# A change to a kernel

A Trainium2 kernel in raw Bass. Each change is traced through the code before it is run; then its result is given, and at the end why.

## The inputs

From the reference program:

~~~python
kernel_name = 'mk_flamingo_gated_d4_seqx_r8_f17b95'
~~~

The reference program's inputs, by name, type and shape:

~~~text
x: float32 [16, 64, 128]
ctx_1024: float32 [16, 64, 128]
mask_BxS_ff1: float32 [16, 64]
mask_BxS2_ik0: int32 [16, 64]
g_xattn: float32 [4]
g_ffn: float32 [4]
L0_ffn_gate_w: float32 [8, 128]
L0_ffn_gate_b: float32 [8]
L0_ffn_w1: float32 [8, 128, 512]
L0_ffn_b1: float32 [8, 512]
L0_ffn_w2: float32 [8, 512, 128]
L0_ffn_b2: float32 [8, 128]
L1_xattn_wq: float32 [128, 128]
L1_xattn_bq: float32 [128]
L1_xattn_wk: float32 [128, 128]
L1_xattn_bk: float32 [128]
L1_xattn_wv: float32 [128, 128]
L1_xattn_bv: float32 [128]
L1_xattn_wo: float32 [128, 128]
L1_xattn_bo: float32 [128]
L1_ffn_Wg: float32 [8, 128]
L1_ffn_W1: float32 [8, 352, 128]
L1_ffn_W2: float32 [8, 128, 352]
L1_ffn_W3: float32 [8, 352, 128]
L2_xattn_Ws: float32 [128, 128]
L2_xattn_W: float32 [128, 128]
L2_xattn_w: float32 [128, 1]
L2_xattn_b: float32 [1, 128]
L2_xattn_Wcw: float32 [1, 128]
L2_xattn_bcw: float32 [1]
L2_xattn_Wcb: float32 [1, 128]
L2_xattn_bcb: float32 [1]
L2_ffn_Wg: float32 [16, 128]
L2_ffn_W1: float32 [16, 128, 128]
L2_ffn_b1: float32 [16, 128]
L2_ffn_W2: float32 [16, 128, 128]
L2_ffn_b2: float32 [16, 128]
L2_ffn_W3: float32 [16, 128, 128]
L2_ffn_b3: float32 [16, 128]
L3_xattn_W_q: float32 [128, 128]
L3_xattn_W_k: float32 [128, 128]
L3_xattn_W_v: float32 [128, 128]
L3_xattn_W_o: float32 [128, 128]
L3_ffn_shared_up: float32 [1, 128, 512]
L3_ffn_shared_down: float32 [1, 512, 128]
L3_ffn_routed_up: float32 [8, 128, 512]
L3_ffn_routed_down: float32 [8, 512, 128]
L3_ffn_router_w: float32 [128, 8]
~~~

## The kernel

This version passes the check below. Parts that the changes do not touch are left out, as marked.

~~~python
import itertools
from contextlib import ExitStack
import numpy as np
import concourse.bass as bass
from concourse import mybir
F32 = mybir.dt.float32
F32R = mybir.dt.float32r
BF16 = mybir.dt.bfloat16
I32 = mybir.dt.int32
ACT = mybir.ActivationFunctionType
ALU = mybir.AluOpType
AX = mybir.AxisListType.X
P = 128
B, S = 16, 64
T = B * S
TILES = T // P
HALF = T // 2
HT = TILES // 2
HEADS, HD = 16, 8
PAIRS = B // 2
EPS = 1e-5
# ... lines 22 to 43 stand in the diff
    "p_attn1": {"rope": (4, S), "hmask": (4,), "rmask": (2,), "abias": (7,), "attn1": (6, P), "wg0": (8,), "gb0": (8,), "mb0": (8, 5)},
    "p_rest": {"attn3": (6, P), "wg1": (8,), "wg2": (16,), "before": (4, 4), "wg3": (8,), "l2w": (2, P), "l2pad": (63,), "l2uv": (2,), "l2b": (3,),
               "perm": (P,), "mb2": (16, 2), "mb2out": (P,)},
    "p_bf16": {"ident16": (P,), "warm": (4 * P,)},
# ... lines 48 to 51 left out
def flamingo(nc, a, out):
    ctx = ExitStack()
    with ctx:
# ... lines 55 to 60 left out
        n_hi = sb("n_hi", [P, T], F32R)
        n_lo = sb("n_lo", [P, T], F32R)
# ... lines 63 to 72 left out
        work = sb("work", [P, 12 * T])
# ... lines 74 to 77 left out
        h_act = sb("h_act", [P, 2, T])
        h_hi = sb("h_hi", [P, 2, T], F32R)
        h_lo = sb("h_lo", [P, 2, T], F32R)
# ... lines 81 to 83 left out
        for name, fields in PACKS.items():
            total = sum(int(np.prod(shape)) for shape in fields.values())
            tile = sb(name, [P, total], BF16 if name == "p_bf16" else F32)
            at_col = 0
            for field, shape in fields.items():
                size = int(np.prod(shape))
# ... lines 90 to 93 left out
        ident, cen_w, tg = packed["ident"], packed["cen"], packed["gates"]
# ... lines 95 to 110 left out
        gT = sb("gT", [16, T])
# ... lines 112 to 116 left out
        ps = ctx.enter_context(nc.psum_tensor("ps", [P, 8, 512], F32))
# ... lines 118 to 122 left out
        SCB = (2, 0)
        DOTS = (6, 5)
# ... lines 125 to 128 left out
        VBANK = (6, 0)
        pairs = work[:, 0:12 * T].rearrange("p (r c) -> p r c", r=6)
        g_all = work[:, 4 * T:12 * T].rearrange("p (e t) -> p e t", e=8)
# ... lines 132 to 138 stand in the diff
            return w[:, (e % 8) * 2 * P:(e % 8 + 1) * 2 * P]
        def down2(e):
            at_col = STAGE * 2 * P + (e % 8) * P
            return w_f32[:, at_col:at_col + P]
# ... lines 143 to 148 left out
        ln = {k: sem(f"ln_{k}") for k in ("mean", "xc", "sq", "var", "eps", "rstd", "bc", "n", "hi", "lo")}
        pre = {k: sem(f"pre_{k}") for k in ("kv", "scan", "proj", "k", "v", "vcp", "txt", "txtcp", "uv", "uvcp", "uv_dram", "uv_in", "wo")}
        at = {k: sem(f"at_{k}") for k in ("q", "qT", "q_rows_lo", "q_rows_hi", "kexp", "sc", "max", "sub", "exp", "tr", "trcp", "pv", "ao", "aot", "aocp", "proj")}
        x2 = {k: sem(f"x2_{k}") for k in ("feat", "fb", "sumA", "sumB", "tanh", "dot", "soft", "exp", "wb", "tw", "d", "bc")}
        once = {k: sem(f"rt_{k}") for k in ("logit", "cur", "e", "w", "gtr", "gT", "rows")}
        mo = [{k: sem(f"m{m.layer}_{k}") for k in ["hid", "act", "h_used", "whu", "wlu", "wlu_first"] + ["mul"] * m.gated
              + (["scaled", "sel"] if m.layer == 2 else ["hi", "lo", "whd", "wld", "wld_first", "gate", "acc"]) + ["xn"] * (m.layer == 3)} for m in MOES]
        w_in = [[sem(f"w{m.layer}_in{u}") for u in range(m.slots if m.layer != 2 else 0)] for m in MOES]
        w2_up_in, w2_down_in = [sem(f"w2_up_in{u}") for u in range(STAGE)], [sem(f"w2_down_in{u}") for u in range(8)]
        g_in = [sem(f"g_in{e}") for e in range(8)]
# ... lines 159 to 165 left out
                ins.then_inc(s, 1)
                eng.wait_ge(s, count[0])
            return link
# ... lines 169 to 178 stand in the diff
            if e < first:
                eng.wait_ge(s[f"wl{part}_first"], e + 1)
            else:
# ... lines 182 to 187 stand in the diff
            return (pairs[:, g % 6].rearrange("p (f s) -> p f s", s=S), bcast(features[:, f:f + 32], 2, S), bcast(txt[:, b * S:(b + 1) * S], 1, 32))
        block = ctx.enter_context(nc.Block())
        @block.sync
        def _(sp):
            sp.dma_start(x[:, :], a["xT"]).then_inc(in_x, 16)
            sp.dma_start(packed["p_first"][:, :], a["p_first"]).then_inc(in_pack["p_first"], 16)
            sp.dma_start(ctxT[:, :], a["ctxT"]).then_inc(in_ctx, 16)
            sp.dma_start(packed["p_attn1"][:, :], a["p_attn1"]).then_inc(in_pack["p_attn1"], 16)
            sp.dma_start(packed["p_rest"][:, :], a["p_rest"]).then_inc(in_pack["p_rest"], 16)
            def load(m, e):
# ... lines 198 to 201 left out
                dst = w_f32[:, u * m.width:(u + 1) * m.width]
                src = a[f"w{m.layer}"][bass.ds(e, 1)].rearrange("e p w -> (e p) w")
                sp.dma_start(dst, src).then_inc(w_in[m.layer][u], 16)
            def load_up2(e):
                m = MOES[2]
                if e >= STAGE:
                    low_ready(sp, m, e - STAGE, "u")
                src = a["w2"][bass.ds(e, 1), :, 0:m.up].rearrange("e p w -> (e p) w")
                sp.dma_start(up2_f32(e), src).then_inc(w2_up_in[e % STAGE], 16)
# ... lines 211 to 222 stand in the diff
                    last = MOES[m.layer - 1]
                    low_ready(sp, last, last.experts - 1, "u")
                    if m.layer != 3:
                        low_ready(sp, last, last.experts - 1, "d")
                if m.layer == 2:
                    for e in range(STAGE):
                        load_up2(e)
                    for e in range(8):
                        load_down2(e)
                    for e in range(STAGE, 12):
                        load_up2(e)
# ... lines 234 to 247 stand in the diff
                        sp.wait_ge(mo[2]["h_used"], last.total)
                    load(m, e)
                if m.layer == 0:
                    sp.dma_start(packed["p_bf16"][:, :].bitcast(mybir.dt.uint16), a["p_bf16"]).then_inc(in_pack["p_bf16"], 16)
                    sp.dma_start(qmask[:, :], a["mask_rows"]).then_inc(in_pack["mask"], 16)
                for e in range(m.slots, 2 * m.slots):
                    load(m, e)
                if m.layer == 0:
                    sp.wait_ge(pre["uvcp"], 1)
                    sp.dma_start(uv_rows, uv_line[:, :]).then_inc(pre["uv_dram"], 16)
                    sp.wait_ge(pre["uv_dram"], 16)
                    for r in range(2):
                        line = bcast(uv_rows[r].rearrange("(b s) -> b s", s=S), 1, 2)
                        for q in range(4):
                            sp.dma_start(uv[32 * q:32 * q + 32, r], line).then_inc(pre["uv_in"], 16)
                sp.wait_ge(once["gT"], m.layer + 1)
                sp.dma_start(g_rows[m.layer], gT[0:m.routed, :]).then_inc(once["rows"], 16)
                sp.wait_ge(once["rows"], 16 * (m.layer + 1))
# ... lines 266 to 269 left out
            for t in range(2):
                sp.wait_ge(x_done[t], 8)
                sp.dma_start(out[:, half(t)], x[:, half(t)]).then_inc(s_out, 16)
            sp.wait_ge(s_out, 32)
        @block.tensor
        def _(pe):
# ... lines 276 to 282 left out
            def norm_var(j, t):
                pe.wait_ge(ln["sq"], 2 * j + t + 1)
                for i in range(HT):
                    c = t * HT + i
                    mm = pe.matmul(ps[:, 2 + t, i:i + 1], sq[:, c * P:(c + 1) * P], var_w[:, :], start=True, stop=True)
                mm.then_inc(ln["var"], 1)
            def norm_spread(j, t):
                pe.wait_ge(ln["rstd"], 2 * j + t + 1)
                for i in range(HT):
                    c = t * HT + i
                    mm = pe.matmul(ps[:, 4 + t, i * P:(i + 1) * P], rstd[:, c:c + 1].broadcast_to([P, P]), ident, start=True, stop=True)
                mm.then_inc(ln["bc"], 1)
            def logits(m, t):
                E = m.routed
                pe.wait_ge(ln["n"], 2 * (2 * m.layer + 1) + t + 1)
                for c in range(t * HT, (t + 1) * HT):
                    mm = pe.matmul(ps[:, 6, c * E:(c + 1) * E], n[:, c * P:(c + 1) * P], wg[m.layer], start=True, stop=True)
                mm.then_inc(once["logit"], 1)
# ... lines 301 to 329 left out
            def prepare_values(i, q, part=None):
# ... lines 331 to 333 left out
                for b in range(4 * q + 2 * (part or 0), 4 * q + (2 if part == 0 else 4)):
                    for h2 in range(2):
                        mm = pe.matmul(ps[h2 * S:(h2 + 1) * S, VBANK[i] + q % 2, (b % 4) * P:(b % 4 + 1) * P],
# ... lines 337 to 342 left out
            def prepare_weighted():
                pe.wait_ge(in_pack["p_rest"], 16)
                for t in range(2):
                    mm = pe.matmul(ps[0:2, 4 + t], l2uvpad, ctxT[:, half(t)], start=True, stop=True)
                mm.then_inc(pre["uv"], 1)
            def attention(i):
# ... lines 349 to 359 left out
                def scores(p):
# ... lines 361 to 366 left out
                    for low in range(2):
                        cols = slice(256 * low, 256 * low + 256)
                        for top in range(2):
                            rows = slice(64 * top, 64 * top + 64)
                            for b in range(2):
                                c = p * P + b * S
                                mm = pe.matmul(ps[b * S:(b + 1) * S, SCB[p % 2] + top, cols], q_rows[rows, low, c:c + S],
                                               kexp[rows, 2 * p + b], start=True, stop=True)
                    mm.then_inc(at["sc"], 1)
                def turn(p):
# ... lines 377 to 380 left out
                    for hp in range(8):
                        if hp % 4 == 0 and g:
                            pe.wait_ge(at["trcp"], 2 * g - 1 + hp // 4)
                        mm = pe.transpose(ps[:, 4 + hp // 4, (hp % 4) * P:(hp % 4 + 1) * P],
# ... lines 385 to 387 left out
                def values(p):
# ... lines 389 to 391 left out
                    for hp in range(8):
                        if hp % 4 == 0:
                            pe.wait_ge(at["trcp"], 2 * g + 1 + hp // 4)
                        for b in range(2):
                            mm = pe.matmul(ps[b * S:(b + 1) * S, 6, hp * 18:(hp + 1) * 18],
# ... lines 397 to 432 left out
            def pair_sums():
# ... lines 434 to 437 left out
                for g in range(2 * B):
# ... lines 439 to 451 left out
                    for q in range(4):
                        mm = pe.matmul(ps[32 * q:32 * q + 32, DOTS[g // B]], l2pad[:, 31 - g:63 - g],
                                       pairs[:, g % 6, q * 512:(q + 1) * 512], start=(g % B == 0), stop=(g % B == B - 1))
                    mm.then_inc(x2["dot"], 1)
                norm_var(5, 0)
                keep_busy(8, 3)
                norm_spread(5, 0)
                keep_busy(4, 3)
                for r in range(2):
# ... lines 461 to 467 stand in the diff
                def products(dst, e, lo, size, rows, hi, low, first=True, last=True):
                    passes = [(w_hi, hi), (w_hi, low), (w_lo, hi)]
                    for c, (wt, mv) in enumerate(passes):
                        for i in range(len(dst)):
                            mm = pe.matmul(dst[i], wap(wt, e, lo, size, rows), mv[i],
# ... lines 473 to 534 stand in the diff
                    for c in range(TILES):
                        mm = pe.transpose(ps[0:E, 6 + c // HT, (c % HT) * P:(c % HT + 1) * P], w[:, c], ident)
                    mm.then_inc(once["gtr"], 1)
                def out_bias():
# ... lines 539 to 548 stand in the diff
                    pe.wait_ge(ln["lo"], 2 * L + 1)
                    up(0)
                logits(m, 1)
                if L == 0:
                    prepare_weighted()
# ... lines 554 to 575 stand in the diff
            pe.wait_ge(in_pack["p_first"], 16)
            pe.wait_ge(consts, 1)
            norm(0)
# ... lines 579 to 600 left out
        def _(act):
# ... lines 602 to 604 left out
            def norm_copy(j, t):
                act.copy(xc[:, half(t)], ps[:, t]).then_inc(ln["xc"], 1)
            def norm_high(j, t):
                act.wait_ge(ln["n"], 2 * j + t + 1)
                act.copy(n_hi[:, half(t)], n[:, half(t)]).then_inc(ln["hi"], 1)
# ... lines 610 to 621 left out
                    norm_high(j, t)
            def split_hi_up(m, e):
                s, u = mo[m.layer], e % m.slots
# ... lines 625 to 647 stand in the diff
                        split_hi_down(m, e)
            def prepare_text():
                act.activation(exp_table[:, :], minus_half[:, 0:1], ACT.Exp)
                for t in range(2):
                    act.wait_ge(pre["txt"], t + 1)
                    act.copy(txt[:, half(t)], ps[:, 6 + t]).then_inc(pre["txtcp"], 1)
            def attention(i):
# ... lines 655 to 665 left out
                for p in range(PAIRS):
# ... lines 667 to 672 left out
                    for hh in range(2):
# ... lines 674 to 676 left out
                        act.copy(p_tr[:, p % 2, half(hh)], ps[:, 4 + hh]).then_inc(at["trcp"], 1)
# ... lines 678 to 690 left out
            def pair_sums():
                for t in range(2):
                    act.wait_ge(x2["feat"], t + 1)
                    act.copy(xc[:, half(t)], ps[:, FEAT[t]]).then_inc(x2["fb"], 1)
# ... lines 695 to 707 left out
                for e in range(STAGE, STAGE + 2):
                    split_hi_up(MOES[2], e)
                softmax_exp(1)
                for e in range(STAGE + 2, 8):
                    split_hi_up(MOES[2], e)
# ... lines 713 to 719 stand in the diff
                else:
# ... lines 721 to 749 stand in the diff
                    src = h_part[step % 4][0:size]
                    act.copy(h_hi[0:size, (step % 4) // 2, half(step % 2)], src).then_inc(s["hi"], 1)
# ... lines 752 to 762 stand in the diff
                        if step == 11:
                            copy_gates()
                        if step % 2 and 8 <= (step + 9) // 2 < m.experts:
                            split_hi_up(m, (step + 9) // 2)
                elif m.gated:
                    for step in range(m.total + 1):
                        if step < m.total:
                            hidden(step)
                        if step >= 1:
# ... lines 772 to 785 stand in the diff
            act.activation(diag[:, :], ctxT[:, :], ACT.Square).then_inc(pre["kv"], 1)
            norm(0)
            first_weights(MOES[0])
            norm(1)
            act.wait_ge(pre["uv"], 1)
            act.copy(uv_line[:, :], ps[0:2, 4:6].rearrange("p a c -> p (a c)")).then_inc(pre["uvcp"], 1)
# ... lines 792 to 809 left out
        def _(dve):
            link = linker(dve, dve_link)
            def norm_eps(j, t):
                dve.wait_ge(ln["var"], 2 * j + t + 1)
                dve.tensor_scalar(var_eps[:, t * HT:(t + 1) * HT], ps[:, 2 + t, 0:HT], EPS, None, ALU.add).then_inc(ln["eps"], 1)
            def norm_out(j, t):
                dve.wait_ge(ln["bc"], 2 * j + t + 1)
                dve.wait_ge(ln["xc"], 2 * j + t + 1)
                dve.tensor_tensor(n[:, half(t)], xc[:, half(t)], ps[:, 4 + t], ALU.mult).then_inc(ln["n"], 1)
            def norm_low(j, t):
                dve.wait_ge(ln["hi"], 2 * (j // 2) + t + 1)
                dve.tensor_tensor(n_lo[:, half(t)], n[:, half(t)], n_hi[:, half(t)].bitcast(F32), ALU.subtract).then_inc(ln["lo"], 1)
            def norm(j, between=None):
                for step in (norm_eps, norm_out) + (norm_low,) * (j % 2):
                    if between and step is norm_out:
                        between()
# ... lines 826 to 834 stand in the diff
            def rotate(dst, t, banks, tab, bias):
                v = dst[:, half(t)].rearrange("p (b s) -> p b s", s=S)
                tmp = ps[:, banks + 1].rearrange("p (b s) -> p b s", s=S)
                b0 = abias[:, bias:bias + 1] if bias is not None else 0.0
                b1 = abias[:, bias + 1:bias + 2] if bias is not None else 0.0
                dve.scalar_tensor_tensor(v, ps[:, banks].rearrange("p (b s) -> p b s", s=S), b0, bcast(rope[:, tab], 1, 8), ALU.add, ALU.mult)
# ... lines 841 to 845 left out
            def prepare_values(i, q):
# ... lines 847 to 850 left out
                for h2 in range(2):
                    rows = slice(64 * h2, 64 * h2 + 64)
                    src = ps[rows, VBANK[i] + q % 2].rearrange("p (b h c d) -> p (b h) c d", b=4, h=8, c=2)[:, :, h2]
                    dst = vblk[i][rows, 4 * q:4 * q + 4].rearrange("p b h (c d) -> p (b h) c d", c=2)[:, :, h2, 0:8]
                    ins = dve.tensor_copy(dst, src)
                ins.then_inc(pre["vcp"], 1)
            def attention(i):
                base = PAIRS * i
                for t in range(2):
# ... lines 860 to 862 left out
                    dve.tensor_scalar(q_rows[:, 0, half(t)], qT[:, half(t)], rmask[:, 0:1], None, ALU.mult).then_inc(at["q_rows_lo"], 1)
                def soft(p):
# ... lines 865 to 871 left out
                    dve.tensor_tensor(s_sub[:, p % 2].rearrange("p (h k) -> p h k", k=S), sc, bcast(mx[:, p % 2], 2, S),
                                      ALU.subtract).then_inc(at["sub"], 1)
                def output(p):
# ... lines 875 to 880 left out
                    dve.tensor_tensor(ao[:, p % 2].rearrange("p (h d) -> p h d", d=HD), o[:, :, 0:HD], bcast(rsum[:, p % 2], 2, HD),
                                      ALU.mult).then_inc(at["ao"], 1)
# ... lines 883 to 978 left out
            def route(m, between=lambda: None):
                E = m.routed
# ... lines 981 to 993 left out
                    link(dve.tensor_tensor(same, same, bcast(packed["before"], 1, TILES), ALU.mult))
# ... lines 995 to 1003 left out
            def weigh_chosen(m, between=lambda: None):
                s, L, E = mo[m.layer], m.layer, m.routed
                e, w, chosen = (route_view(k, E) for k in ("e", "w", "chosen"))
                dve.wait_ge(once["e"], m.layer + 1)
                total, inv = rt_m[:, 0, 0:TILES], rt_m[:, 1, 0:TILES]
# ... lines 1009 to 1014 left out
                dve.tensor_tensor(w, w, bcast(inv, 2, E), ALU.mult).then_inc(once["w"], 1)
            def split_lo(m, e, part):
                s, o = mo[m.layer], (e % m.slots) * m.width
                if m.layer == 2:
                    dve.wait_ge(s["whu"], e + 1)
                    dve.tensor_tensor(up2(w_lo, e), up2_f32(e), up2(w_hi, e).bitcast(F32), ALU.subtract).then_inc(s["wlu"], 1)
                    return
                c0, c1 = (0, m.up) if part == "u" else (m.up, m.width)
                dve.wait_ge(s[f"wh{part}"], e + 1)
                dve.tensor_tensor(w_lo[:, o + c0:o + c1], w_f32[:, o + c0:o + c1], w_hi[:, o + c0:o + c1].bitcast(F32),
# ... lines 1025 to 1069 stand in the diff
                        dve.wait_ge(s["acc"], e)
                    dve.tensor_tensor(x[:, :], x[:, :], y_g[:, e % 2], ALU.add).then_inc(s["acc"], 1)
                lg = ps[:, 6, 0:TILES * E].rearrange("p (c e) -> p c e", e=E)
                cur = route_view("cur", E)
                if L == 0:
                    dve.wait_ge(once["logit"], 2 * (m.layer + 1))
                    link(dve.tensor_tensor(route_view("lg", E), lg, bcast(gb0, 1, TILES), ALU.add))
                    lg = route_view("lg", E)
                if L != 2:
                    dve.wait_ge(once["logit"], 2 * (m.layer + 1))
# ... lines 1080 to 1092 stand in the diff
                        step = next(steps)
                        product(step)
                        if step % 2 and STAGE + step // 2 < m.experts:
                            split_lo(m, STAGE + step // 2, "u")
                    route(m, ahead)
                    weigh_chosen(m, ahead)
                    for step in steps:
                        if step < m.total:
                            product(step)
                            if step % 2 and STAGE + step // 2 < m.experts:
                                split_lo(m, STAGE + step // 2, "u")
                        if 0 <= step - 12 < m.total:
                            scale(step - 12)
# ... lines 1106 to 1112 stand in the diff
                    product(0)
                    route(m)
                    product(1)
                    weigh_chosen(m)
                    low(0)
                    for step in range(2, m.total + 1):
                        if step < m.total:
# ... lines 1120 to 1132 stand in the diff
                    for step in range(m.total):
# ... lines 1134 to 1150 stand in the diff
                        continue
                    g = g_all[:, e % 8, half(t)]
                    dve.wait_ge(g_in[e % 8], g_loads(m, e))
                    if L == 0:
                        link(dve.scalar_tensor_tensor(dst, yy, moe_bias[0][:, e, 4:5], g, ALU.add, ALU.mult))
                    else:
                        link(dve.tensor_tensor(dst, yy, g, ALU.mult))
                    dve.tensor_tensor(xh, xh, dst, ALU.add).then_inc(x_done[t], 1)
# ... lines 1159 to 1167 left out
            dve.tensor_tensor_scan(h_act[:, 1], h_act[:, 0], diag[:, :], 0.0, ALU.mult, ALU.add).then_inc(pre["scan"], 1)
# ... lines 1169 to 1177 left out
            dve.tensor_scalar(wqk1[:, 5], wqk1[:, 5], tg[:, 1:2], None, ALU.mult).then_inc(pre["wo"], 1)
# ... lines 1179 to 1183 left out
            dve.tensor_scalar(wqk3[:, 5], wqk3[:, 5], tg[:, 3:4], None, ALU.mult).then_inc(pre["wo"], 1)
# ... lines 1185 to 1202 left out
        def _(pool):
# ... lines 1204 to 1222 left out
            def expand_keys(i, q):
                src = kT[i][:, 4 * q * S:4 * (q + 1) * S].rearrange("p (b k) -> p b k", b=4)
# ... lines 1225 to 1262 left out
def constants():
# ... lines 1264 to 1277 left out
    c["before"] = np.tile(np.tril(np.ones((4, 4), np.float32), -1).reshape(1, 16), (P, 1))
# ... lines 1279 to 1336 left out
~~~

## The check

Each version is built for the chip and then run in the instruction-level simulator with its race detector on. The run must end, and the outputs must be finite and agree with the reference within bounds. A version can fail by a data race, a semaphore race, a deadlock, NaN or inf, wrong values, a read of memory that it has not written, or a refusal by the build. The simulator fills memory that was never written with NaN and refuses most reads of bytes that still belong to an earlier tile.

## Change 1, to the kernel above

~~~diff
--- before.py
+++ after.py
@@ -22,22 +22,50 @@
 DECAY = 0.9
 NEG = -1e30
 class Moe:
-    def __init__(self, layer, experts, hidden, gated, slots, topk, ahead, routed=None):
+    def __init__(self, layer, experts, hidden, gated, slots, topk, ahead, orders, routed=None):
         self.layer, self.experts, self.gated, self.slots, self.topk, self.ahead = layer, experts, gated, slots, topk, ahead
         self.routed = routed or experts
         self.hidden = hidden
         self.chunks = [(f, min(P, hidden - f)) for f in range(0, hidden, P)]
-        self.n = len(self.chunks) * (2 if gated else 1)
-        self.total = self.n * experts
         self.up = hidden * (2 if gated else 1)
         self.width = self.up + P * len(self.chunks)
-        self.gates = 2 if gated else 1
-        self.down_total = self.total + (not gated)
+        self.steps = []
+        for kind, group in orders:
+            pieces = range(len(self.chunks))
+            if kind == "halves":
+                self.steps += [(e, k, t) for t in range(2) for e in group for k in pieces]
+            elif kind == "pieces":
+                self.steps += [(e, k, t) for e in group for k in pieces for t in range(2)]
+            else:
+                self.steps += [(e, k, None) for e in group for k in pieces]
+        self.total = len(self.steps)
+        size = [2 if t is None else 1 for _, _, t in self.steps]
+        self.end = list(itertools.accumulate(size))
+        self.begin = [b - a for a, b in zip(size, self.end)]
+    def index(self, e, t=None):
+        return [i for i, s in enumerate(self.steps) if s[0] == e and (t is None or s[2] in (None, t))]
+    def done(self, e, t=None):
+        return self.index(e, t)[-1] + 1
+    def freed(self, step):
+        return len([b for b in self.begin if b < self.end[step] - 4])
+    def lag(self, e, quarters, t=None):
+        at = self.end[self.done(e, t) - 1] + quarters
+        return next((i for i, end in enumerate(self.end) if end >= at), None)
+    def last_of(self, t):
+        return max(i + 1 for i, s in enumerate(self.steps) if s[2] in (None, t))
+    def ahead_of(self, step):
+        if self.gated:
+            return min(step + self.ahead + 1, self.total)
+        return len([b for b in self.end if b <= (self.end[step] if step >= 0 else 0) + 4])
+    def who(self, step, quarters, t=None):
+        return [e for e in range(self.experts) if self.lag(e, quarters, t) == step]
+def each(*experts):
+    return [[e] for e in experts]
 MOES = [
-    Moe(0, 8, 512, False, 2, 2, 2),
-    Moe(1, 8, 352, True, 2, 2, 3),
-    Moe(2, 16, 128, True, 8, 4, 14),
-    Moe(3, 9, 512, False, 2, 2, 2, routed=8),
+    Moe(0, 8, 512, False, 2, 2, 2, [("whole", [e]) for e in range(8)]),
+    Moe(1, 8, 352, True, 2, 2, 3, [("pieces", [e]) for e in range(8)]),
+    Moe(2, 16, 128, True, 8, 4, 14, [("pieces", [e]) for e in range(16)]),
+    Moe(3, 9, 512, False, 2, 2, 2, [("whole", [e]) for e in range(9)], routed=8),
 ]
 PACKS = {
     "p_first": {"gates": (8,), "ident": (P,), "cen": (P,)},
@@ -132,7 +160,7 @@
         h_part = [h_act[:, i // 2, (i % 2) * HALF:(i % 2 + 1) * HALF] for i in range(4)]
         h_part += [y_g[:, i // 2, (i % 2) * HALF:(i % 2 + 1) * HALF] for i in range(4)]
         h_part += [spare[:, half_at:half_at + HALF] for spare in (txt, xc, sq, diag) for half_at in (0, HALF)]
-        STAGE, SPREAD_BY_PE = 4, 2
+        STAGE, SPREAD_BY_PE = 4, 4
         def up2_f32(e):
             return w_f32[:, (e % STAGE) * 2 * P:(e % STAGE + 1) * 2 * P]
         def up2(w, e):
@@ -169,10 +197,8 @@
         def half(t):
             return slice(t * HALF, (t + 1) * HALF)
         def g_loads(m, e):
-            def by_dma(o):
-                return range(SPREAD_BY_PE if o.layer == 2 else 0, o.routed)
-            before = sum(len([x for x in by_dma(o) if x % 8 == e % 8]) for o in MOES[:m.layer])
-            return 16 * (before + len([x for x in by_dma(m) if x % 8 == e % 8 and x <= e]))
+            before = sum(len(range(e % 8, o.routed, 8)) for o in MOES[:m.layer])
+            return 16 * (before + len(range(e % 8, e + 1, 8)))
         def low_ready(eng, m, e, part):
             s = mo[m.layer]
             first = STAGE if m.layer == 2 else m.slots
@@ -182,6 +208,15 @@
                 eng.wait_ge(s[f"wl{part}"], e - first + 1)
         def acc_bank(m, e):
             return 4 if m.layer == 2 else 4 + 2 * (e % 2)
+        def gates_through(m, e, t):
+            return 2 * e + t + 1 if m.gated else e + 1
+        def quarter(m, step):
+            return m.begin[step] % 4
+        def places(tile, m, step):
+            q = quarter(m, step)
+            return tile[:, q // 2] if m.steps[step][2] is None else tile[:, q // 2, half(q % 2)]
+        def halves_of(t):
+            return range(2) if t is None else [t]
         POOL_SUMS = [g for g in range(2 * B) if g % 2]
         def sum_of(g, features):
             b, f = g // 2, (g // 2) % (B // 2) * S + 32 * (g % 2)
@@ -211,12 +246,13 @@
             def load_down2(e):
                 m = MOES[2]
                 if e >= 8:
-                    sp.wait_ge(mo[2]["h_used"], 2 * (e - 7))
+                    sp.wait_ge(mo[2]["h_used"], m.done(e - 8))
                 src = a["w2"][bass.ds(e, 1), :, m.up:m.width].rearrange("e p w -> (e p) w")
                 sp.dma_start(down2(e), src).then_inc(w2_down_in[e % 8], 16)
             def spread(m, e):
-                if e >= 8 and not (m.layer == 2 and e < 8 + SPREAD_BY_PE):
-                    sp.wait_ge(mo[m.layer]["scaled"], 2 * (e - 7))
+                if e >= 8:
+                    sp.wait_ge(mo[m.layer]["scaled"], m.done(e - 8))
+                    sp.wait_ge(g_in[e % 8], g_loads(m, e - 8))
                 sp.dma_start(g_all[:, e % 8], g_rows[m.layer][e:e + 1, :].broadcast_to([P, T])).then_inc(g_in[e % 8], 16)
             for m in MOES:
                 if m.layer:
@@ -234,14 +270,13 @@
                     sp.wait_ge(once["gT"], 3)
                     sp.dma_start(g_rows[2], gT[0:16, :]).then_inc(once["rows"], 16)
                     sp.wait_ge(once["rows"], 16 * 3)
-                    for e in range(SPREAD_BY_PE, 8 + SPREAD_BY_PE):
+                    for e in range(8):
                         spread(m, e)
                     for e in range(12, 16):
                         load_up2(e)
                     for e in range(8, 16):
                         load_down2(e)
-                        if e + SPREAD_BY_PE < 16:
-                            spread(m, e + SPREAD_BY_PE)
+                        spread(m, e)
                     continue
                 for e in range(m.slots):
                     if m.layer == 3 and e == 1:
@@ -461,7 +496,7 @@
                     weights_out(1, r)
             def moe(m):
                 s, L = mo[m.layer], m.layer
-                N, E = m.n, m.routed
+                E = m.routed
                 def wap(w, e, lo, size, rows=P):
                     at_col = (e % m.slots) * m.width + lo
                     return w[0:rows, at_col:at_col + size]
@@ -473,62 +508,61 @@
                                            start=(first and c == 0), stop=(last and c == 2))
                     return mm
                 def up(step):
-                    e, k, sl = step // N, step % N, step % 2
-                    if k == 0:
+                    e, k, t = m.steps[step]
+                    if step == m.index(e)[0]:
                         low_ready(pe, m, e, "u")
+                    if not m.gated:
+                        if m.freed(step):
+                            pe.wait_ge(s["act"], m.freed(step))
+                        f, size = m.chunks[k]
+                        q = quarter(m, step)
+                        mm = products([ps[0:size, q + i] for i in range(len(halves_of(t)))], e, f, size, P,
+                                      [n_hi[:, half(i)] for i in halves_of(t)], [n_lo[:, half(i)] for i in halves_of(t)])
+                        mm.then_inc(s["hid"], 1)
+                        return
+                    sl = step % 2
                     if step >= 2:
-                        pe.wait_ge(s["mul" if m.gated else "act"], step - 1)
+                        pe.wait_ge(s["mul"], step - 1)
                     if L == 2:
                         for i in range(2):
                             hi, lo = (up2(w, e)[:, i * P:(i + 1) * P] for w in (w_hi, w_lo))
                             dst = ps[:, 2 * sl + i]
-                            pe.matmul(dst, hi, n_hi[:, half(k)], start=True, stop=False)
-                            pe.matmul(dst, hi, n_lo[:, half(k)], start=False, stop=False)
-                            mm = pe.matmul(dst, lo, n_hi[:, half(k)], start=False, stop=True)
+                            pe.matmul(dst, hi, n_hi[:, half(t)], start=True, stop=False)
+                            pe.matmul(dst, hi, n_lo[:, half(t)], start=False, stop=False)
+                            mm = pe.matmul(dst, lo, n_hi[:, half(t)], start=False, stop=True)
                         mm.then_inc(s["hid"], 1)
                         return
-                    if not m.gated:
-                        f, size = m.chunks[k]
-                        mm = products([ps[0:size, 2 * sl + t] for t in range(2)], e, f, size, P,
-                                      [n_hi[:, half(t)] for t in range(2)], [n_lo[:, half(t)] for t in range(2)])
-                    else:
-                        f, size = m.chunks[k // 2]
-                        t = k % 2
-                        for i in range(2):
-                            mm = products([ps[0:size, 2 * sl + i]], e, i * m.hidden + f, size, P, [n_hi[:, half(t)]], [n_lo[:, half(t)]])
+                    f, size = m.chunks[k]
+                    for i in range(2):
+                        mm = products([ps[0:size, 2 * sl + i]], e, i * m.hidden + f, size, P, [n_hi[:, half(t)]], [n_lo[:, half(t)]])
                     mm.then_inc(s["hid"], 1)
                 def down(step):
-                    e, k = step // N, step % N
+                    e, k, t = m.steps[step]
                     acc = acc_bank(m, e)
                     if L == 2:
-                        if k == 0:
+                        if step == m.index(e)[0]:
                             pe.wait_ge(w2_down_in[e % 8], 16 * (e // 8 + 1))
                         pe.wait_ge(s["scaled"], step + 1)
-                        pe.matmul(ps[:, acc + k], down2(e), h_part[step % 16], start=False, stop=(e == m.experts - 1)).then_inc(s["h_used"], 1)
+                        pe.matmul(ps[:, acc + t], down2(e), h_part[step % 16], start=False, stop=(step + 1 == m.last_of(t))).then_inc(s["h_used"], 1)
                         return
                     pe.wait_ge(s["lo"], step + 1)
-                    if k == 0:
+                    if step == m.index(e)[0]:
                         low_ready(pe, m, e, "d")
                     if L == 0 and step == 0:
                         pe.wait_ge(pre["uvcp"], 1)
-                    if k < m.gates:
+                    if step == m.index(e, t)[0]:
                         if e == 1:
                             pe.wait_ge(once["gT"], L + 1)
                         if e >= 2:
-                            pe.wait_ge(s["gate"], m.gates * (e - 2) + k + 1)
-                    ci = k // 2 if m.gated else k
-                    f, size = m.chunks[ci]
-                    ends = {"first": ci == 0, "last": ci == len(m.chunks) - 1}
+                            pe.wait_ge(s["gate"], gates_through(m, e - 2, t))
+                    f, size = m.chunks[k]
+                    ends = {"first": k == 0, "last": k == len(m.chunks) - 1}
                     if m.gated:
                         hv = [[h[0:size, (step % 4) // 2, half(step % 2)]] for h in (h_hi, h_lo)]
-                        products([ps[:, acc + k % 2]], e, m.up + ci * P, P, size, hv[0], hv[1], **ends).then_inc(s["h_used"], 1)
-                        return
-                    hv = [[h[0:size, step % 2, half(t)] for t in range(2)] for h in (h_hi, h_lo)]
-                    if step == m.total - 1:
-                        for t in range(2):
-                            products([ps[:, acc + t]], e, m.up + ci * P, P, size, [hv[0][t]], [hv[1][t]], **ends).then_inc(s["h_used"], 1)
                     else:
-                        products([ps[:, acc + t] for t in range(2)], e, m.up + ci * P, P, size, hv[0], hv[1], **ends).then_inc(s["h_used"], 1)
+                        q = quarter(m, step)
+                        hv = [[h[0:size, (q + i) // 2, half((q + i) % 2)] for i in range(len(halves_of(t)))] for h in (h_hi, h_lo)]
+                    products([ps[:, acc + i] for i in halves_of(t)], e, m.up + k * P, P, size, hv[0], hv[1], **ends).then_inc(s["h_used"], 1)
                 def turn_gates():
                     pe.wait_ge(once["w"], L + 1)
                     w = route_view("w", E)
@@ -539,10 +573,11 @@
                     pe.wait_ge(once["gT"], L + 1)
                     for t in range(2):
                         pe.matmul(ps[:, 4 + t], packed["mb2out"][0:E, :], gT[0:E, half(t)], start=True, stop=False)
-                def spread_gate(e, t):
-                    if e:
-                        pe.wait_ge(s["scaled"], 2 * (e - 1) + t + 1)
-                    pe.matmul(ps[:, 6 + t], ident[0:E, e:e + 1].broadcast_to([E, P]), gT[0:E, half(t)], start=True, stop=True).then_inc(s["sel"], 1)
+                def spread_gate(step):
+                    e, _, t = m.steps[step]
+                    if step >= 2:
+                        pe.wait_ge(s["scaled"], step - 1)
+                    pe.matmul(ps[:, 6 + step % 2], ident[0:E, e:e + 1].broadcast_to([E, P]), gT[0:E, half(t)], start=True, stop=True).then_inc(s["sel"], 1)
                 if L == 0:
                     logits(m, 0)
                 if m.gated:
@@ -554,22 +589,22 @@
                 pe.wait_ge(ln["lo"], 2 * L + 2)
                 if not m.gated:
                     up(0)
-                for step in range(1, m.ahead):
+                for step in range(1, m.ahead_of(-1)):
                     up(step)
                     if L == 2 and step == 11:
                         turn_gates()
                 if L == 2:
                     out_bias()
-                    for t in range(2):
-                        spread_gate(0, t)
+                    for step in range(2):
+                        spread_gate(step)
                 for step in range(m.total):
-                    if step + m.ahead < m.total:
-                        up(step + m.ahead)
+                    for later in range(m.ahead_of(step - 1), m.ahead_of(step)):
+                        up(later)
                     if L == 1 and step == 0:
                         turn_gates()
                     down(step)
-                    if L == 2 and step + 2 < 2 * SPREAD_BY_PE:
-                        spread_gate((step + 2) // 2, step % 2)
+                    if L == 2 and step + 2 < SPREAD_BY_PE:
+                        spread_gate(step + 2)
                     if not m.gated and step == 0:
                         turn_gates()
             pe.wait_ge(in_x, 16)
@@ -625,23 +660,23 @@
                 if m.layer == 2:
                     act.wait_ge(w2_up_in[e % STAGE], 16 * (e // STAGE + 1))
                     if e >= 8:
-                        act.wait_ge(s["hid"], 2 * (e - 7))
+                        act.wait_ge(s["hid"], m.done(e - 8))
                     act.copy(up2(w_hi, e), up2_f32(e)).then_inc(s["whu"], 1)
                     return
                 act.wait_ge(w_in[m.layer][u], 16 * (e // m.slots + 1))
                 if e >= m.slots:
-                    act.wait_ge(s["hid"], m.n * (e - m.slots + 1))
+                    act.wait_ge(s["hid"], m.done(e - m.slots))
                 o = u * m.width
                 act.copy(w_hi[:, o:o + m.up], w_f32[:, o:o + m.up]).then_inc(s["whu"], 1)
             def split_hi_down(m, e):
                 s, u = mo[m.layer], e % m.slots
                 if e >= m.slots:
-                    act.wait_ge(s["h_used"], m.n * (e - m.slots + 1))
+                    act.wait_ge(s["h_used"], m.done(e - m.slots))
                 o = u * m.width
                 act.copy(w_hi[:, o + m.up:o + m.width], w_f32[:, o + m.up:o + m.width]).then_inc(s["whd"], 1)
             def first_weights(m):
                 if m.layer:
-                    act.wait_ge(mo[m.layer - 1]["h_used"], MOES[m.layer - 1].down_total)
+                    act.wait_ge(mo[m.layer - 1]["h_used"], MOES[m.layer - 1].total)
                 for e in range(STAGE if m.layer == 2 else m.slots):
                     split_hi_up(m, e)
                     if m.layer != 2:
@@ -713,7 +748,7 @@
                 weights_tanh(1)
             def moe(m):
                 s, L = mo[m.layer], m.layer
-                N, E = m.n, m.routed
+                E = m.routed
                 if L == 2:
                     act.wait_ge(once["logit"], 2 * (m.layer + 1))
                     act.activation(route_view("e", E), ps[:, 6, 0:TILES * E].rearrange("p (c e) -> p c e", e=E), ACT.Sigmoid).then_inc(once["e"], 1)
@@ -721,29 +756,30 @@
                     act.wait_ge(once["cur"], (1, 2, 0, 3)[m.layer])
                     act.activation(route_view("e", E), route_view("cur", E), ACT.Exp).then_inc(once["e"], 1)
                 def hidden(step):
-                    e, k, sl = step // N, step % N, step % 2
+                    e, k, t = m.steps[step]
                     act.wait_ge(s["hid"], step + 1)
                     if not m.gated:
-                        if step >= 2:
-                            act.wait_ge(s["lo"], step - 1)
+                        if m.freed(step):
+                            act.wait_ge(s["lo"], m.freed(step))
+                        q = quarter(m, step)
+                        src = ps[:, q] if t is not None else ps[:, q:q + 2].rearrange("p a c -> p (a c)")
                         kw = {"bias": moe_bias[0][:, e, k:k + 1]} if L == 0 else {}
-                        act.activation(h_act[:, sl], ps[:, 2 * sl:2 * sl + 2].rearrange("p a c -> p (a c)"), ACT.Gelu, **kw).then_inc(s["act"], 1)
+                        act.activation(places(h_act, m, step), src, ACT.Gelu, **kw).then_inc(s["act"], 1)
                         return
                     parts = 16 if L == 2 else 4
                     if step >= parts:
                         act.wait_ge(s["h_used" if L == 2 else "lo"], step - parts + 1)
-                    size = m.chunks[k // 2][1]
+                    size = m.chunks[k][1]
                     kw = {"bias": moe_bias[2][:, e, 0:1]} if L == 2 else {}
-                    act.activation(h_part[step % parts][0:size], ps[0:size, 2 * sl], ACT.Silu, **kw).then_inc(s["act"], 1)
+                    act.activation(h_part[step % parts][0:size], ps[0:size, 2 * (step % 2)], ACT.Silu, **kw).then_inc(s["act"], 1)
                 def high(step):
                     if not m.gated:
-                        sl = step % 2
                         act.wait_ge(s["act"], step + 1)
-                        if step >= 2:
-                            act.wait_ge(s["h_used"], step - 1)
-                        act.copy(h_hi[:, sl], h_act[:, sl]).then_inc(s["hi"], 1)
+                        if m.freed(step):
+                            act.wait_ge(s["h_used"], m.freed(step))
+                        act.copy(places(h_hi, m, step), places(h_act, m, step)).then_inc(s["hi"], 1)
                         return
-                    size = m.chunks[step % N // 2][1]
+                    size = m.chunks[m.steps[step][1]][1]
                     act.wait_ge(s["mul"], step + 1)
                     if step >= 4:
                         act.wait_ge(s["h_used"], step - 3)
@@ -752,11 +788,11 @@
                 def copy_gates():
                     act.wait_ge(once["gtr"], L + 1)
                     act.copy(gT[0:E, :], ps[0:E, 6:8].rearrange("p a c -> p (a c)")).then_inc(once["gT"], 1)
-                def next_weights(step, up_at, down_at):
-                    for at_step, split in ((up_at, split_hi_up), (down_at, split_hi_down)):
-                        e = (step - at_step) // N + m.slots
-                        if (step - at_step) % N == 0 and m.slots <= e < m.experts:
-                            split(m, e)
+                def next_weights(step, up_after, down_after):
+                    for after, split in ((up_after, split_hi_up), (down_after, split_hi_down)):
+                        for e in m.who(step, after):
+                            if e + m.slots < m.experts:
+                                split(m, e + m.slots)
                 if L == 2:
                     for step in range(m.total):
                         hidden(step)
@@ -772,14 +808,14 @@
                             high(step - 1)
                         if step == 4:
                             copy_gates()
-                        next_weights(step, N, N + 3)
+                        next_weights(step, 1, 4)
                 else:
                     for step in range(m.total):
                         hidden(step)
                         high(step)
                         if step == 2:
                             copy_gates()
-                        next_weights(step, N - 1, N + 1)
+                        next_weights(step, 0, 4)
             act.wait_ge(in_pack["p_first"], 16)
             act.activation(tg, tg, ACT.Tanh).then_inc(tg_ready, 1)
             act.wait_ge(in_ctx, 16)
@@ -826,9 +862,9 @@
                     for t in range(2):
                         step(j, t)
             def norm_rest(j):
-                norm_eps(j, 1)
                 if j != 5:
                     norm_out(j, 0)
+                norm_eps(j, 1)
                 norm_low(j, 0)
                 norm_out(j, 1)
                 norm_low(j, 1)
@@ -1025,45 +1061,45 @@
                                   ALU.subtract).then_inc(s[f"wl{part}"], 1)
             def moe(m):
                 s, L = mo[m.layer], m.layer
-                N, E = m.n, m.routed
+                E = m.routed
                 parts = 16 if L == 2 else 4
                 def product(step):
-                    e, sl, size = step // N, step % 2, m.chunks[step % N // 2][1]
+                    e, k, _ = m.steps[step]
+                    sl, size = step % 2, m.chunks[k][1]
                     h = h_part[step % parts][0:size]
                     dve.wait_ge(s["act"], step + 1)
                     b3 = moe_bias[2][:, e, 1:2] if L == 2 else 0.0
                     dve.scalar_tensor_tensor(h, ps[0:size, 2 * sl + 1], b3, h, ALU.add, ALU.mult).then_inc(s["mul"], 1)
                 def scale(step):
-                    e, h = step // N, h_part[step % parts]
+                    (e, _, t), h = m.steps[step], h_part[step % parts]
                     dve.wait_ge(s["mul"], step + 1)
-                    if e < SPREAD_BY_PE:
+                    if step < SPREAD_BY_PE:
                         dve.wait_ge(s["sel"], step + 1)
                         dve.tensor_tensor(h, h, ps[:, 6 + step % 2], ALU.mult).then_inc(s["scaled"], 1)
                         return
                     dve.wait_ge(g_in[e % 8], g_loads(m, e))
-                    dve.tensor_tensor(h, h, g_all[:, e % 8, half(step % 2)], ALU.mult).then_inc(s["scaled"], 1)
+                    dve.tensor_tensor(h, h, g_all[:, e % 8, half(t)], ALU.mult).then_inc(s["scaled"], 1)
                 def low(step):
                     dve.wait_ge(s["hi"], step + 1)
                     if m.gated:
-                        size = m.chunks[step % N // 2][1]
-                        at_slot = (slice(0, size), (step % 4) // 2, half(step % 2))
+                        size = m.chunks[m.steps[step][1]][1]
+                        hi, lo = (h[0:size, (step % 4) // 2, half(step % 2)] for h in (h_hi, h_lo))
                         src = h_part[step % parts][0:size]
                     else:
-                        at_slot = (slice(0, P), step % 2)
-                        src = h_act[:, step % 2]
-                    dve.tensor_tensor(h_lo[at_slot], src, h_hi[at_slot].bitcast(F32), ALU.subtract).then_inc(s["lo"], 1)
+                        hi, lo, src = (places(h, m, step) for h in (h_hi, h_lo, h_act))
+                    dve.tensor_tensor(lo, src, hi.bitcast(F32), ALU.subtract).then_inc(s["lo"], 1)
                 def gate(e, t=None):
                     acc, toks = acc_bank(m, e), slice(0, T) if t is None else half(t)
                     yy = ps[:, acc:acc + 2].rearrange("p a c -> p (a c)") if t is None else ps[:, acc + t]
                     dst, g = y_g[:, e % 2, toks], g_all[:, e % 8, toks]
-                    dve.wait_ge(s["h_used"], N * (e + 1) if t is None else N * e + N - 1 + t)
+                    dve.wait_ge(s["h_used"], m.done(e, t))
                     dve.wait_ge(g_in[e % 8], g_loads(m, e))
                     if L == 0:
                         dve.scalar_tensor_tensor(dst, yy, moe_bias[0][:, e, 4:5], g, ALU.add, ALU.mult).then_inc(s["gate"], 1)
                     else:
                         dve.tensor_tensor(dst, yy, g, ALU.mult).then_inc(s["gate"], 1)
                 def accumulate(e):
-                    dve.wait_ge(s["gate"], m.gates * (e + 1))
+                    dve.wait_ge(s["gate"], gates_through(m, e, 1))
                     if L == 3 and e == 0:
                         dve.wait_ge(s["xn"], 1)
                     if e:
@@ -1080,13 +1116,11 @@
                     link(dve.tensor_reduce(rt_m[:, 3, 0:TILES], lg, AX, ALU.max))
                     dve.tensor_tensor(cur, lg, bcast(rt_m[:, 3, 0:TILES], 2, E), ALU.subtract).then_inc(once["cur"], 1)
                     dve.wait_ge(once["cur"], (1, 2, 0, 3)[L])
-                def at_expert(step, first):
-                    return (step - first) // N if step >= first and (step - first) % N == 0 else None
-                def next_weights(step, up_at, down_at):
-                    for at_step, part in ((up_at, "u"), (down_at, "d")):
-                        e = at_expert(step, at_step)
-                        if e is not None and e + m.slots < m.experts:
-                            split_lo(m, e + m.slots, part)
+                def next_weights(step, up_after, down_after):
+                    for after, part in ((up_after, "u"), (down_after, "d")):
+                        for e in m.who(step, after):
+                            if e + m.slots < m.experts:
+                                split_lo(m, e + m.slots, part)
                 if L == 2:
                     steps = itertools.count()
                     def ahead():
@@ -1106,7 +1140,7 @@
                         if step == m.total + 11:
                             break
                     for t in range(2):
-                        dve.wait_ge(s["h_used"], m.total - 1 + t)
+                        dve.wait_ge(s["h_used"], m.last_of(t))
                         dve.tensor_tensor(x[:, half(t)], ps[:, 4 + t], x[:, half(t)], ALU.add).then_inc(x_done[t], 1)
                     return
                 if m.gated:
@@ -1120,13 +1154,13 @@
                             product(step)
                         low(step - 1)
                         for t in range(2):
-                            e = at_expert(step, N + 3 + t)
-                            if e is not None and e < m.experts - 1:
-                                gate(e, t)
-                        e = at_expert(step, N + 5)
-                        if e is not None and e < m.experts - 1:
-                            accumulate(e)
-                        next_weights(step, N + 1, N + 4)
+                            for e in m.who(step, 5, t):
+                                if e < m.experts - 1:
+                                    gate(e, t)
+                        for e in m.who(step, 6):
+                            if e < m.experts - 1:
+                                accumulate(e)
+                        next_weights(step, 2, 5)
                 else:
                     route(m)
                     weigh_chosen(m)
@@ -1134,17 +1168,17 @@
                         low(step)
                         if L == 3 and step == 1:
                             dve.scalar_tensor_tensor(x[:, :], n[:, :], tg[:, 7:8], x[:, :], ALU.mult, ALU.add).then_inc(s["xn"], 1)
-                        e = at_expert(step, N + 1)
-                        if e is not None and e < m.experts - 1:
-                            gate(e)
-                        e = at_expert(step, N + 2)
-                        if e is not None and e < m.experts - 1:
-                            accumulate(e)
-                        next_weights(step, N, N + 3)
+                        for e in m.who(step, 4):
+                            if e < m.experts - 1:
+                                gate(e)
+                        for e in m.who(step, 6):
+                            if e < m.experts - 1:
+                                accumulate(e)
+                        next_weights(step, 2, 8)
                 e = m.experts - 1
                 dve.wait_ge(s["acc"], e)
                 for t in range(2):
-                    dve.wait_ge(s["h_used"], m.down_total - 1 + t)
+                    dve.wait_ge(s["h_used"], m.last_of(t))
                     yy, xh, dst = ps[:, acc_bank(m, e) + t], x[:, half(t)], y_g[:, e % 2, half(t)]
                     if e >= E:
                         dve.scalar_tensor_tensor(xh, yy, tg[:, 4 + L:5 + L], xh, ALU.mult, ALU.add).then_inc(x_done[t], 1)
~~~

### Trace

1. Hunks in order.
 - `Moe`: explicit `steps`, `begin`, `end`, `index`, `done`, `freed`, `lag`, `ahead_of`, `who`. `n`, `gates` and `down_total` go.
 - `SPREAD_BY_PE` goes from 2 to 4.
 - `g_loads` counts every routed expert. `gates_through`, `quarter`, `places`, `halves_of` are new.
 - SP: `load_down2` wait, `spread` waits on `scaled` and `g_in`, spreads in order 0..15.
 - PE: `up`, `down`, `spread_gate`, lookahead. The split last `h_used` increment goes.
 - ACT: waits and `next_weights` offsets.
 - DVE: `norm_rest` order, `product`, `scale`, `low`, `gate`, `accumulate`, offsets, final waits.

2. Tables. Layers 0 and 3 are "whole": 4 chunks per expert, size 2, so `begin` = 0,2,4.. and `end` = 2,4,6.. with 32 and 36 steps. Layer 1 is "pieces": 352 gives chunks 128, 128, 96, so 6 steps per expert and 48 in all, `end` = step+1. Layer 2 has 2 steps per expert, 32 in all. The old `N` was 4, 6, 2, 4. Order (e, k, t) for layer 1 equals the old `k // 2`, `k % 2`. Every positional argument of the `MOES` calls lines up with `ahead, orders, routed`.

3. Does `freed` free a slot too soon? For whole steps it counts 2i < 2(step+1)-4, which is step-1 entries for step ≥ 1. Step 0 gives 0, step 1 gives 0, step 2 gives 1, step 31 gives 30. The old waits were `step - 1` from step 2 on. `quarter` gives 0, 2, 0, 2, so banks q, q+1 equal the old 2*sl, 2*sl+1, and `places` returns `tile[:, 0]` or `tile[:, 1]`. Both sides match for `act`, `lo` and `h_used`.

4. Lookahead. Whole: `ahead_of(-1)` counts end ≤ 4, giving 2, so the prologue runs `up(1)`. At step 0, `range(2, 3)` gives `up(2)`; at step 15, `range(17, 18)`; at step 31, the last of layer 0, `range(32, 32)` is empty. Gated: `ahead_of(-1)` = ahead, then one per trip, capped at `total`. The same sequence of `up` calls results, so `up` never outruns the `act` or `mul` it needs.

5. Lags, whole. `lag(e, q)` is the first i with 2(i+1) ≥ 8(e+1)+q. ACT q=0 gives 4e+3 and q=4 gives 4e+5 (old N-1, N+1). DVE q=2 gives 4e+4, q=8 gives 4e+7 (old N, N+3); gate q=4 gives 4e+5 and accumulate q=6 gives 4e+6 (old N+1, N+2). Last needed accumulate: layer 0 e=6 at 30 < 32; layer 3 e=7 at 34 < 36. None is dropped.

6. Lags, layer 1. i = 6e+5+q. ACT 1 and 4 give 6e+6, 6e+9 (old N, N+3). DVE 2 and 5 give 6e+7, 6e+10 (old N+1, N+4). Gate for t=0: `done(e,0)` = 6e+5, so i = 6e+9; t=1 gives 6e+10; accumulate 6e+11. The question is whether e=6 accumulate fits: 47 is the last index of `end`, so it is not `None`, and the DVE loop reaches 48. It runs.

7. Could dropping the extra `h_used` leave a wait above the maximum? Layers 0 and 3 now increment once per step: `products(...).then_inc(s["h_used"], 1)` reaches 32 and 36. The waits that used `down_total` are `first_weights`, now `.total`, and the final DVE wait, now `m.last_of(t)`, which is 32 or 36 for both t since t is None in the steps. In layer 1 `last_of` is 47 and 48; in layer 2, 31 and 32. All are reachable. The last down covers both halves in one `products` call, and the increment rides on its last matmul. The Trainium skill page on TensorE states that matmuls complete in program order, so both banks are written when it fires. That also keeps DVE off the bank while PE writes it.

8. PE `down`. For whole steps `hv` indexes `(q+i)//2`, `half((q+i)%2)`: q=0 gives slot 0 halves 0 and 1, q=2 gives slot 1. `acc + i` for i in 0, 1 matches. For layer 1 `halves_of(t)` is `[t]`, one destination and one moving operand. The accumulator wait fires at `index(e, t)[0]`: 6e for t=0, 6e+1 for t=1, the old k=0 and k=1. `gates_through(m, e-2, t)` = 2(e-2)+t+1 or e-1, both as before. Start and stop flags follow k=0 and the last k. In layer 2, stop falls on steps 30 and 31, the two last writers of banks 4 and 5.

9. PE gate spreading. `SPREAD_BY_PE` now counts steps: 4 steps are experts 0 and 1. `spread_gate(0)`, `(1)` go unwaited; `(2)` waits `scaled` ≥ 1, `(3)` ≥ 2, so banks 6 and 7 have been read. DVE takes `step < 4`, waiting `sel` ≥ step+1. The four increments match the four waits.

10. Do the new DMA spreads for experts 0 and 1 in layer 2 break `g_all` or `g_in`? Slots 0 and 1 receive an unread load. Before, slots 0 and 1 were also filled at this point (experts 8 and 9), behind the same `once["gT"]` ≥ 3. The second load of slot 0 now waits `scaled` ≥ `done(0)` = 2 and `g_in[0]` ≥ `g_loads(m, 0)`. Per layers: before = 1+1, plus 1, so 48; `g_loads(m, 8)` = 64. The DMA page of the Trainium skill says one queue orders nothing and that two in-flight DMAs on one semaphore can satisfy a wait early. The added `g_in` wait orders the overwrite and prevents that. Layer 3 slot 0 expects 16*(1+1+2+1) = 80, and five loads occur.

11. Deadlock with the later spreads? `spread(8)` now sits behind `load_down2(8)`, which waits `h_used` ≥ 2. Its reader is `scale(16)` at DVE trip 28. `down(1)` needs `scaled` 2, made at trip 13, and is preceded on PE by `up(15)`, which needs `mul` ≥ 14, made earlier. The preceding `load_up2(15)` needs `split_lo` of expert 11, at trip 15, where `scale(3)` uses `sel`. `scale(4)` at trip 16 needs `g_in[2]`, from the first eight spreads. `spread(15)` waits `scaled` ≥ 16 and sits behind `h_used` ≥ 16, while its reader is `scale(30)`. `down(15)` needs only scaled 16, at trip 27, and `up(29)` needs `mul` 28, made by `product(27)` in that same trip before `scale(15)`. No cycle closes.

12. `norm_rest`: `norm_out(j, 0)` now precedes `norm_eps(j, 1)`. It waits `bc` ≥ 2j+1, which needs `rstd` 2j+1 for half 0 only. The PE and ACT bodies of this path are left out in part; the printed `norm_spread(j, 0)` asks nothing of half 1. Bank 3 is now read after `n` of half 0. Who could overwrite it? `logits(m, 0)` writes bank 6; gated `up(0)` waits `ln["lo"]` ≥ 2L+1, and `norm_low(j, 0)` follows `norm_eps(j, 1)` on the in-order DVE queue, with banks 0 and 1 as target anyway. Banks 2 and 3 wait for `lo` 2L+2. For j=5 the order is unchanged.

13. Remaining operands: `places(...)` yields [P, T] slices for activation, copy and subtract, with `hi.bitcast(F32)` kept; no dtype or size changes. Shared helpers are defined before the blocks. A leftover use of `m.n` in the omitted lines cannot be examined; every printed use is replaced.

14. The rewrite reproduces the old step numbers in all four layers. The riskiest new access is the reload of `g_all` slots 0 and 1 in layer 2, closed by `sp.wait_ge(g_in[e % 8], g_loads(m, e - 8))`. Next is the DVE norm order, whose partners are partly omitted. The forecast is a pass.

Verdict before the run: it passes the check (chance of passing: 86 in 100).

### Result

The version passed the check.

## Why change 1 passed

A near version failed with a data race:

~~~text
RaceCondition: Single-core race (core 0)
WRITE(work) without proper synchronization with prior op WRITE(work) that updates g_in0 to 48, but this WRITE only waited on g_in0 >= 32. Both are SDMA packets (numbered per (queue, engine) ring, over the whole run, in the order their producers registered them): prior is packets on HWDGE queue of SP (qSPDynamicHW) engines 0,1,2,3,4,5,6,7,8,9,10,11,12,13,14,15 (#71 on engine 0); current is packets on HWDGE queue of SP (qSPDynamicHW) engines 0,1,2,3,4,5,6,7,8,9,10,11,12,13,14,15 (#84 on engine 0): same ring (engine 0), but no packet from #71 up to (not including) #84 carries DMB or WB, and a bit [cut]
[cut]
~~~

From that version to this one:

~~~diff
--- before.py
+++ after.py
@@ -253,4 +253,5 @@
                 if e >= 8:
                     sp.wait_ge(mo[m.layer]["scaled"], m.done(e - 8))
+                    sp.wait_ge(g_in[e % 8], g_loads(m, e - 8))
                 sp.dma_start(g_all[:, e % 8], g_rows[m.layer][e:e + 1, :].broadcast_to([P, T])).then_inc(g_in[e % 8], 16)
             for m in MOES:
~~~

The easiest place to break is the reuse of slot 0 (likewise slot 1) of `g_all` in layer 2. `for e in range(8): spread(m, e)` now also loads the gates of experts 0 and 1. Their four steps take the `if step < SPREAD_BY_PE:` branch in `scale`, which waits `s["sel"]`, reads PSUM and returns before `dve.wait_ge(g_in[e % 8], ...)`. So `scaled` reaching `m.done(0)` = 2 says nothing about whether the load of expert 0 has landed.

Expert 8 writes the same slot again. The added `sp.wait_ge(g_in[e % 8], g_loads(m, e - 8))` asks for 16*(1+1+1) = 48 on `g_in[0]`, which is that load's full count; expert 8 then raises it to 64.

The near version lacked only this line. Its message names a write to `work`, the tensor behind `g_all`, overlapping a prior write that "updates g_in0 to 48", while the later one "only waited on g_in0 >= 32". The count 32 is the total after layers 0 and 1. The pair is most likely expert 0's and expert 8's spreads. The message itself counts the shared SP ring as no order. The Trainium skill's DMA page agrees: the dependent DMA must wait for the earlier one's full completion count. The kernel before the change needed no such wait, because its `spread` range began at `SPREAD_BY_PE` = 2, so slots 0 and 1 got only one layer 2 load each.

On a chip. No chip run of this version is shown, and a pass in the simulator leaves that open.

The trace in hindsight. The forecast was right. Step 10 decided it: it found the unread load in slots 0 and 1, counted 48 and 64, and closed on the added `g_in` wait. It did not say why `scaled` fails to cover that load, namely that `scale` returns on the `sel` path before its `g_in` wait. One phrase there is false: "one queue orders nothing". The skill's DMA page says descriptors within one queue of one engine start in order; it is the completion of their writes that is not ordered. The recounted lags, lookahead, `h_used` totals and layer 2 trips hold. Step 12 rested partly on left-out PE and ACT lines, and step 13 left an unseen use of `m.n` open; the pass settles the first for the simulator only, and the second altogether.

To carry over. When a change adds a DMA load that no instruction reads, check that the next DMA into the same slot is ordered behind that load, as here by a wait for its own full count, since a consumer's semaphore need not cover a load that the consumer did not wait for.
